# A change to a kernel

A Trainium2 kernel in raw Bass. Each change is traced through the code before it is run; then its result is given, and at the end why.

## The inputs

From the reference program:

~~~python
kernel_name = 'mk_gnn_resnorm_d4_gnn_r32_b8b70f'
~~~

The reference program's inputs, by name, type and shape:

~~~text
x: float32 [3125, 128]
src: int32 [100000]
dst: int32 [100000]
edge_weight: float32 [100000]
L0_gnn_W1: float32 [512, 128]
L0_gnn_b1: float32 [512]
L0_gnn_W2: float32 [128, 512]
L0_gnn_b2: float32 [128]
L1_gnn_W: float32 [128, 128]
L1_gnn_att_src: float32 [4, 32]
L1_gnn_att_dst: float32 [4, 32]
L1_gnn_bias: float32 [128]
L1_gnn_ln_w: float32 [128]
L1_gnn_ln_b: float32 [128]
L1_gnn_prelu_w: float32 [1]
L2_gnn_W: float32 [128, 128]
L2_gnn_att_l: float32 [1, 8, 16]
L2_gnn_att_r: float32 [1, 8, 16]
L2_gnn_W_res: float32 [128, 128]
L3_gnn_ln1_g: float32 [128]
L3_gnn_ln1_b: float32 [128]
L3_gnn_W: float32 [128, 128]
L3_gnn_att_src: float32 [4, 32]
L3_gnn_att_dst: float32 [4, 32]
L3_gnn_gat_b: float32 [128]
L3_gnn_ln2_g: float32 [128]
L3_gnn_ln2_b: float32 [128]
L3_gnn_w1: float32 [128, 256]
L3_gnn_b1: float32 [256]
L3_gnn_w2: float32 [256, 128]
L3_gnn_b2: float32 [128]
~~~

## The kernel

This version passes the check below. Parts that the changes do not touch are left out, as marked.

~~~python
from contextlib import ExitStack
import concourse.bass as bass
from concourse import mybir
F32 = mybir.dt.float32
I32 = mybir.dt.int32
ALU = mybir.AluOpType
ACT = mybir.ActivationFunctionType
AX = mybir.AxisListType
P = 128
N = 3125
E = 100000
F = 128
NODE_TILES = -(-N // P)
NPAD = NODE_TILES * P
# ... lines 15 to 34 stand in the diff
CW = 16
CUNITS_E = -(-EDGE_TILES // CB)
CWINS = -(-N // CW)
CHUNK = 28
CHUNKS = -(-(CUNITS_E + CWINS - 1) // CHUNK)
CUNITS = CHUNKS * CHUNK
# ... lines 41 to 49 stand in the diff
    def __init__(self, eng, sem):
        self.eng, self.sem, self.n = eng, sem, 0
    def __call__(self, ins):
        self.n += 1
        ins.then_inc(self.sem, 1)
        self.eng.wait_ge(self.sem, self.n)
def over(ap, shape):
    return ap.to_broadcast(shape)
class Net:
    pass
class Phase:
    used = []
# ... lines 62 to 68 left out
    def semaphore(self, name):
# ... lines 70 to 73 left out
def phase(nc, *names):
    ph = Phase(nc)
    return ph, [ph.semaphore(n) for n in names]
# ... lines 77 to 79 left out
    Phase.used = []
    nc.all_engine_barrier()
def allocate(nc, ctx, m):
    def sb(name, shape, dt=F32):
        return ctx.enter_context(nc.sbuf_tensor(name, shape, dt))
    m.iota = sb("iota_row", [P, P])
    m.ident = sb("identity", [P, P])
    m.x = sb("node_x", [P, NODE_TILES, F])
    m.tab = sb("node_table", [P, NODE_TILES, F + 8])
    m.acc = sb("node_sums", [P, NODE_TILES, F + 8])
    m.drel = sb("lane_dst_rel", [P, LANES])
    m.src = sb("lane_src", [P, LANES], I32)
# ... lines 92 to 98 stand in the diff
    m.rows_last = [sb(f"rows_{n}", [4, 2, GROUP + 1]) for n in ("spread", "ahead", "back")]
    m.rows_out = [sb(f"rows_{n}_out", [4, 2, GROUP]) for n in ("spread", "ahead", "back")]
    m.before = [sb(f"before_{n}", [P, 4]) for n in ("spread", "ahead", "back")]
    m.old_max = [sb(f"old_max{i}", [P, 4]) for i in range(2)]
    m.ratio = sb("rescale_ratio", [P, 8])
# ... lines 104 to 115 left out
    m.node_no = sb("node_number", [P, NODE_TILES])
    m.step_no = sb("step_number", [P, G], I32)
    m.step_tile = sb("step_edge_tile", [P, G], I32)
    m.step_base = sb("step_node_base", [P, G])
# ... lines 120 to 127 stand in the diff
    W = F + 8
    at = SLOTS * W
# ... lines 130 to 150 stand in the diff
    assert base + 3 * W <= 3 * 8 * LANES
    m.ps = [ctx.enter_context(nc.psum_tensor(f"psum{i}", [P, 1024], F32)) for i in range(4)]
    def dram(name, shape, dt=F32):
        return nc.dram_tensor(name, shape, dt, kind="Internal").ap()
    m.d_table = {H: dram(f"table_{H}", [NPAD, F + H]) for H in (0, 4, 8)}
    m.d_masks = dram("masks", [LANES, len(MASKS) * P], BF16)
    m.d_edge_w = dram("step_edge_weights", [LANES, P])
# ... lines 158 to 163 stand in the diff
    m.counts = [big[:, q * words:(q + 1) * words].bitcast(F16).rearrange("p (u c) -> p u c", c=CCOLS) for q in range(2)]
    at = 2 * words
# ... lines 166 to 172 left out
    third = NODE_TILES * F // 2
    m.parts = [lane[:, i * third:(i + 1) * third].bitcast(BF16).rearrange("p (j f) -> p j f", f=F) for i in range(3)]
    at = 3 * third
    m.key = lane[:, at:at + CB * CG * P // 2].bitcast(F16).rearrange("p (b n) -> p b n", b=CB)
    at += CB * CG * P // 2
    m.low = lane[:, at:at + CB * CG * P // 2].bitcast(F16).rearrange("p (b n) -> p b n", b=CB)
    assert at + CB * CG * P // 2 <= 8 * LANES
    m.agg = [t[:].rearrange("p j f -> p (j f)")[:, 0:NPAD + CW] for t in (m.acc, m.tab)]
VECTORS = ("L0_gnn_b2", "L1_gnn_att_src", "L1_gnn_att_dst", "L1_gnn_bias", "L1_gnn_ln_w", "L1_gnn_ln_b", "L1_gnn_prelu_w",
# ... lines 182 to 187 stand in the diff
def allocate_weights(nc, ctx, m, a):
    w = m.weights
# ... lines 190 to 198 stand in the diff
        w[layer + "_ext"] = ctx.enter_context(nc.sbuf_tensor("w_" + layer + "_ext", [P, F + 2 * H], F32))
def extend_weights(dve, chain, m):
    tmp = m.big[:, 0:F]
    for layer, H, att_src, att_dst in SCORED:
        ext, W = m.weights[layer + "_ext"], m.weights[layer + "_gnn_W"]
# ... lines 204 to 212 left out
    ph, (loaded, iota_done, zeroed) = phase(nc, "params_loaded", "iota_done", "zeroed")
# ... lines 214 to 247 left out
def step_tables(nc, m, a):
    T = EDGE_TILES
    rows = [m.big[:, i * T:(i + 1) * T] for i in range(6)]
    last_i, last_f, begin, begin_all, hit, spare = rows
    at = 6 * T
# ... lines 253 to 256 left out
    ph, (loaded, dve_step, spread, tiles_known, turned, stored) = phase(
        nc, "loaded", "dve_step", "rows_spread", "tiles_known", "j_turned", "j_stored")
# ... lines 259 to 261 left out
    with ph, nc.Block() as block:
# ... lines 263 to 271 left out
        def _(pe):
            pe.wait_ge(dve_step, 5)
            for row, out, n in ((begin, ps_begin, T), (last_f, ps_last, T)):
                for lo in range(0, n, 512):
                    hi = min(lo + 512, n)
# ... lines 277 to 303 left out
    T, JP, at = EDGE_TILES, NODE_TILES * P, 12 * LANES
# ... lines 305 to 309 left out
def step_edges(nc, m, a):
    rows_i, hit, tiles_before = pointer_buffers(m)
    tiles_int = m.pos_first
    def part(i):
        return m.big[:, i * LANES:(i + 1) * LANES].rearrange("p (g e) -> p g e", e=P)
    names = ("dst", "dst_before", "dst_after", "src")
    raw = {n: part(i).bitcast(I32) for i, n in enumerate(names)}
    dst, before, after, src, start, rel, valid, tmp = (part(4 + i) for i in range(8))
    at = 4 * 8 * LANES - len(MASKS) * LANES // 2
# ... lines 319 to 321 left out
    opened = m.arena[:, at - LANES - 9 * G:at - LANES - 8 * G]
# ... lines 323 to 331 stand in the diff
        @block.gpsimd
        def _(pool):
            for n in names:
                for g in range(G):
                    pool.indirect_dma_start(raw[n][:, g, :], None, a[n],
                                            bass.IndirectOffsetOnAxis(ap=m.step_tile[:, g:g + 1], axis=0)).then_inc(gathered, 16)
# ... lines 338 to 341 left out
            for j in range(NODE_TILES):
                pool.indirect_dma_start(rows_i[:, j, :], None, a["dst"],
                                        bass.IndirectOffsetOnAxis(ap=tiles_int[:, j:j + 1], axis=0)).then_inc(rows_in, 16)
            pool.wait_ge(rows_in, 16 * NODE_TILES)
        @block.sync
# ... lines 347 to 355 stand in the diff
            for g in range(G):
                pe.transpose(ps_rel[:, g * P:(g + 1) * P], rel[:, g, :], m.ident[:]).then_inc(turned, 1)
                pe.transpose(ps_src[:, g * P:(g + 1) * P], src[:, g, :], m.ident[:]).then_inc(turned, 1)
            for n, out in enumerate((ps_open, ps_open_back)):
                pe.wait_ge(open_known, n + 1)
# ... lines 361 to 367 left out
        def _(dve):
# ... lines 369 to 374 left out
            dve.tensor_copy(tiles_int[:], tiles_before).then_inc(tiles_known, 1)
            dve.wait_ge(gathered, 16 * len(names) * G)
            for n, out in zip(names, (dst, before, after, src)):
# ... lines 378 to 383 stand in the diff
            chain(dve.tensor_scalar(mask("cap"), valid, -0.5, -2.0 * NEG, ALU.add, ALU.mult))
# ... lines 385 to 408 left out
            dve.engine_nop().then_inc(masks_known, 1)
# ... lines 410 to 415 stand in the diff
            steps = lambda ps: ps[0:4, 0:STEPS].rearrange("p (g s) -> p g s", s=GROUP)
# ... lines 417 to 426 left out
def row_pointers(nc, m, a):
    JP = NODE_TILES * P
    rows_i, _, tiles_before = pointer_buffers(m)
    rows = m.big[:, 0:JP].rearrange("p (j e) -> p j e", e=P)
    at = JP
    in_tile, ptr, ptr_next, s0, s1, s2 = (m.big[:, at + i * NODE_TILES:at + (i + 1) * NODE_TILES] for i in range(6))
    at += 6 * NODE_TILES
    ptr_row, next_row, last = (m.big[:, at + i * P:at + (i + 1) * P] for i in range(3))
    ph, (dve_step, ptr_known, turned, row_known, stored, loaded, deg_known, root) = phase(
        nc, "dve_step", "ptr_known", "ptr_turned", "row_known", "ptr_stored",
        "next_loaded", "degree_known", "root_done")
# ... lines 438 to 508 left out
    ph, (step, known, done) = phase(nc, "dve_step", "act_input_known", "act_done")
    with ph, nc.Block(no_gpsimd_drain=True) as block:
# ... lines 511 to 517 left out
    at = 4 * EDGE_TILES
# ... lines 519 to 528 left out
    dst_i, src_i, rel, ok, high, tmp = (m.big[:, at + i * wide:at + (i + 1) * wide] for i in range(6))
# ... lines 530 to 636 left out
    hi, mid, lo = m.parts
# ... lines 638 to 642 left out
    ph, (turned, taken, cleared) = phase(nc, "own_turned", "own_taken", "odd_cleared")
    blocks = [(j, min(j + 8, NODE_TILES)) for j in range(0, NODE_TILES, 8)]
    with ph, nc.Block(no_gpsimd_drain=True) as block:
# ... lines 646 to 665 left out
def sum_bank(m, q):
    return m.ps[2 + q][:, 0:OUT_COLS]
# ... lines 668 to 678 left out
    to = m.agg[k % 2][:, bass.ds(j, CW)]
    dve.tensor_tensor(to, to, sum_bank(m, q)[:, k * CW:(k + 1) * CW], ALU.add).then_inc(summed, 1)
def count_product(pe, m, q, hi, produced):
    for part in range(3):
# ... lines 683 to 687 left out
    ph, (hot, unit_done, evacuated, stored0, stored1, produced, summed) = phase(
        nc, "onehots_done", "unit_counted", "unit_evacuated", "chunk_stored_0", "chunk_stored_1", "chunk_product", "unit_summed")
    stored = (stored0, stored1)
    def unit_bank(k):
        return m.ps[k % 4 // 2][:, k % 2 * 512:k % 2 * 512 + CCOLS]
    with ph, nc.Block(no_gpsimd_drain=True) as block:
# ... lines 694 to 770 left out
    ph, (loaded0, loaded1, produced, summed) = phase(nc, "chunk_loaded_0", "chunk_loaded_1", "chunk_product", "unit_summed")
    loaded = (loaded0, loaded1)
    with ph, nc.Block(no_gpsimd_drain=True) as block:
# ... lines 774 to 795 left out
    C = w1.shape[1] // P
# ... lines 797 to 801 left out
    ph, (ready, done, out_ready, out_copied) = phase(nc, "hidden_ready", "hidden_done", "out_ready", "out_copied")
    with ph, nc.Block(no_gpsimd_drain=True) as block:
# ... lines 804 to 838 left out
    ph, (turned, taken) = phase(nc, "dinv_turned", "dinv_taken")
    blocks = [(j, min(j + 8, NODE_TILES)) for j in range(0, NODE_TILES, 8)]
    with ph, nc.Block(no_gpsimd_drain=True) as block:
# ... lines 842 to 854 left out
    ph, (turned, taken) = phase(nc, "sums_turned", "sums_taken")
    blocks = [(j, min(j + 8, NODE_TILES)) for j in range(0, NODE_TILES, 8)]
    with ph, nc.Block(no_gpsimd_drain=True) as block:
# ... lines 858 to 870 left out
def gcn(nc, m, a):
    count_tables(nc, m, a)
    spread_dinv(nc, m)
    words = CHUNK * CCOLS // 2
    y, rest = (m.big[:, q * words:q * words + NPAD].rearrange("p (j f) -> p j f", f=F) for q in range(2))
# ... lines 876 to 884 left out
    late = m.big[:, 2 * words:2 * words + NPAD]
# ... lines 886 to 903 left out
def turn_into_sums_from(nc, m, y2):
    ph, (moved,) = phase(nc, "own_moved")
    late = m.big[:, CHUNK * CCOLS:CHUNK * CCOLS + NPAD].rearrange("p (j f) -> p j f", f=F)
    with ph, nc.Block(no_gpsimd_drain=True) as block:
# ... lines 908 to 912 left out
def attend(nc, m, H, a, weighted, self_loops):
    W = F + 8
    C = F // H
    HL = H // 2
    wide = H * GROUP
    ps_score, ps_coef = m.ps[0][:, 0:512], m.ps[0][:, 512:1024]
    ps_rows = [m.ps[1][0:4, i * P:(i + 1) * P] for i in (0, 0, 1)]
# ... lines 920 to 936 stand in the diff
        return range(b * U, min((b + 1) * U, REAL_STEPS))
    def blocks_of(g):
# ... lines 939 to 963 stand in the diff
                if g >= 2:
                    sp.wait_ge(group_scored, g - 1)
                own = slice(g * GROUP, (g + 1) * GROUP)
                for o in range(2):
                    half = slice(o * GROUP, (o + 1) * GROUP)
# ... lines 969 to 1011 stand in the diff
                    pe.wait_ge(scores_taken, g)
                pe.wait_ge(columns_taken, blocks_of(g)[-1] + 1)
# ... lines 1014 to 1025 stand in the diff
                        pe.matmul(ps_drop[:, o:H:2], over(m.select[:, o:o + 1], [P, P]), m.old_max[(g - 1) % 2][:, 0:HL],
                                  start=True, stop=False)
# ... lines 1028 to 1030 left out
                    last = blocks_of(g)[0]
                    pe.wait_ge(messages, last)
                    pe.wait_ge(tails, g)
                pe.wait_ge(exp_done, g + 1)
                for q in range(HL):
                    t = pe.transpose(ps_coef[:, q * P:(q + 1) * P], m.alpha[:, q, :], m.ident[:])
# ... lines 1037 to 1069 stand in the diff
                last, out = m.rows_last[SPREAD], m.rows_out[SPREAD]
                if g:
# ... lines 1072 to 1081 left out
                chain(dve.tensor_copy(m.before[SPREAD][:], ps_back[SPREAD]))
                for q in range(4):
# ... lines 1084 to 1090 stand in the diff
                chain(dve.tensor_tensor(alpha, ps_score[:, 0:wide].rearrange("p (q e) -> p q e", e=P), values[:, 0:HL, :], ALU.add))
                dve.engine_nop().then_inc(scores_taken, 1)
# ... lines 1093 to 1144 left out
                if g:
                    dve.wait_ge(ratio_known, g)
                    ratio = m.ratio[:, 0:H]
                    chain(dve.tensor_scalar(ratio, ratio, -1.0, m.open_hot[:, g:g + 1], ALU.add, ALU.mult))
# ... lines 1149 to 1159 stand in the diff
                at = b * U % GROUP
                rows = slots(b * U, n)[:, :, 0:F].rearrange("p s (h c) -> p s h c", c=C)
                coef = ps_coef.rearrange("p (h s) -> p s h", s=GROUP)[:, at:at + n, 0:H]
                dve.tensor_tensor(rows, rows, over(coef.unsqueeze(3), [P, n, H, C]), ALU.mult).then_inc(messages, 1)
            def onehot(b):
# ... lines 1165 to 1167 left out
                dve.tensor_tensor(m.onehot[b % 2][:, 0:n, :], over(counted.unsqueeze(1), [P, n, P]),
                                  over(m.drel[:, b * U:b * U + n].unsqueeze(2), [P, n, P]), ALU.is_equal).then_inc(hot, 1)
            def add_up(b):
                for k, s in enumerate(steps_of(b)):
                    if k % REGS == 0:
                        n = min(REGS, len(steps_of(b)) - k)
# ... lines 1174 to 1188 stand in the diff
                dve.wait_ge(tails, g + 1)
# ... lines 1190 to 1195 stand in the diff
                dve.wait_ge(summed, min((g + 1) * GROUP, REAL_STEPS))
# ... lines 1197 to 1200 left out
TURNS = NODE_TILES // BLK
# ... lines 1202 to 1224 left out
    chain(dve.scalar_tensor_tensor(out=r, in0=y, scalar=-0.5, in1=y, op0=ALU.mult, op1=ALU.mult))
    chain(dve.tensor_tensor(r, r, var, ALU.mult))
    chain(dve.scalar_tensor_tensor(out=r, in0=r, scalar=1.5, in1=y, op0=ALU.add, op1=ALU.mult))
# ... lines 1228 to 1231 left out
def sums_block(dve, chain, m, H, b, out, self_loops, eps):
# ... lines 1233 to 1241 stand in the diff
        chain(dve.tensor_tensor(own, own, over(m.alone[:, j].unsqueeze(2), [P, BLK, H]), ALU.add))
        chain(dve.scalar_tensor_tensor(out=den, in0=den, scalar=eps, in1=own, op0=ALU.add, op1=ALU.add))
        chain(dve.tensor_tensor(heads(out, H), heads(m.tab[:, j, 0:F], H), over(own.unsqueeze(3), wide), ALU.mult))
        chain(dve.tensor_tensor(out, out, src, ALU.add))
        src = out
# ... lines 1247 to 1251 left out
def node_stage(nc, m, H, w_ext, inp, steps, act_steps, w_res=None, self_loops=True):
    half = H // 2
    cols = BLK * P
    wide = F + 2 * H
# ... lines 1256 to 1264 stand in the diff
    per_block = 2 * len(parts) + (1 if w_res is not None else 0)
    def out(b, k):
        at = k // 3 * 512 + k % 3 * wide
        return m.ps[1 + b % 2][:, at:at + wide]
    def out_part(b, n):
        lo, hi = parts[n]
        return m.ps[1 + b % 2][:, n * 512:n * 512 + (hi - lo) * wide].rearrange("p (k f) -> p k f", f=wide)
    with ph, nc.Block(no_gpsimd_drain=True) as block:
        @block.vector
        def _(dve):
            chain = Chain(dve, dve_step)
            def scores(b):
                dve.wait_ge(tables, per_block * (b + 1))
                j = tiles_of(b)
                spread = m.spread[:, j, :].rearrange("p j (o q) -> p j q o", o=2)
                own = spread[:, :, half:2 * half, :]
                a_src = m.tab[:, j, F:F + H].rearrange("p j (q o) -> p j q o", o=2)
                score = m.inv[:, j, 0:H]
                chain(dve.tensor_tensor(score.rearrange("p j (q o) -> p j q o", o=2), a_src, spread[:, :, 0:half, :], ALU.add))
# ... lines 1284 to 1290 stand in the diff
                        continue
                    if i:
                        dve.wait_ge(act_done[i - 1], b + 1)
# ... lines 1294 to 1301 stand in the diff
                pe.wait_ge(ready, b + 1)
                if b:
                    pe.wait_ge(copied, b)
                for k in range(BLK):
# ... lines 1306 to 1313 stand in the diff
                    if w_res is not None:
                        t = pe.matmul(m.ps[3][:, k * P:(k + 1) * P], lhs, w_res[:], start=True, stop=True)
# ... lines 1316 to 1321 stand in the diff
                    if 0 <= b < TURNS:
                        act.wait_ge(step_done[i], b + 1)
                        to, of, func = act_step(b)
                        act.activation(to, of, func).then_inc(act_done[i], 1)
# ... lines 1326 to 1329 left out
                if c >= 2:
                    act.wait_ge(multiplied, c - 1)
                act.copy(turned_sb[c % 2], m.ps[0][:, 0:cols]).then_inc(copied, 1)
                act.wait_ge(multiplied, c + 1)
                for n, (lo, hi) in enumerate(parts):
                    j = slice(c * BLK + lo, c * BLK + hi)
# ... lines 1336 to 1343 stand in the diff
                sp.wait_ge(tables, per_block * (b + 1))
                j = tiles_of(b)
                sp.dma_start(m.d_table[H].rearrange("(j p) f -> p j f", p=P)[:, j, :], m.tab[:, j, 0:F + H]).then_inc(stored, 16)
            sp.wait_ge(stored, 16 * TURNS)
# ... lines 1348 to 1378 left out
        chain(dve.scalar_tensor_tensor(out=t_b, in0=t_b, scalar=0.0, in1=u_b, op0=ALU.max, op1=ALU.add))
# ... lines 1380 to 1395 left out
        chain(dve.scalar_tensor_tensor(out=o_b, in0=o_b, scalar=0.0, in1=t[:, j, :], op0=ALU.max, op1=ALU.add))
        chain(dve.scalar_tensor_tensor(out=o_b, in0=o_b, scalar=-1.0, in1=m.x[:, j, :], op0=ALU.add, op1=ALU.add))
# ... lines 1398 to 1414 left out
    C = 2
# ... lines 1416 to 1419 left out
    ph, (measured, rooted, summed, summed_rooted, ready, turned, copied, hidden, hidden_done, multiplied, finished, stored_ready, stored, dve_step) = phase(
        nc, "measured", "rooted", "sum_measured", "sum_rooted", "input_ready", "tiles_turned", "turned_copied", "hidden_ready", "hidden_done",
        "product_done", "product_taken", "block_finished", "output_stored", "dve_step")
    full = N // P
    with ph, nc.Block(no_gpsimd_drain=True) as block:
# ... lines 1425 to 1510 left out
    Phase.used, Phase.count = [], 0
# ... lines 1512 to 1519 left out
        summed = gcn(nc, m, a)
# ... lines 1521 to 1567 left out
~~~

## The check

Each version is built for the chip and then run in the instruction-level simulator with its race detector on. The run must end, and the outputs must be finite and agree with the reference within bounds. A version can fail by a data race, a semaphore race, a deadlock, NaN or inf, wrong values, a read of memory that it has not written, or a refusal by the build. The simulator fills memory that was never written with NaN and refuses most reads of bytes that still belong to an earlier tile.

## Change 1, to the kernel above

~~~diff
--- before.py
+++ after.py
@@ -15,20 +15,23 @@
 EDGE_TILES = -(-E // P)
 EPAD = EDGE_TILES * P
 REAL_STEPS = EDGE_TILES + NODE_TILES - 1
-U = 16
+U = 8
 REGS = 8
-PAIRS = -(-REAL_STEPS // (2 * U))
-STEPS = PAIRS * 2 * U
+GROUP = 64
+GROUPS = -(-REAL_STEPS // GROUP)
+STEPS = GROUPS * GROUP
 G = -(-STEPS // P)
 LANES = G * P
 NEG = -1.0e30
 SLOTS = 128
-GROUP = 64
-GROUPS = -(-REAL_STEPS // GROUP)
 BLOCKS = -(-REAL_STEPS // U)
 PER_BANK = 3
 BLOCK_BANKS = -(-U // PER_BANK)
-SUM_BANKS = 5
+AIDED = 6
+MIDDLE = NODE_TILES * P // 2
+HOTS = 5
+AHEAD_HOTS = 5
+PART_HOTS = (3, 2, 3, 2, 3, 2, 3, 2)
 MASKS = ("keep", "reset_ahead", "reset_back", "nostart", "closed_ahead", "closed_back", "cap", "end")
 BLK = 5
 CB = 4
@@ -41,9 +44,10 @@
 CG = -(-CUNITS // P)
 CCOLS = NODE_TILES * CW
 DEPTH = 4
-ARENA = 31312
+ARENA = 32896
 F16 = mybir.dt.float16
 BF16 = mybir.dt.bfloat16
+assert AHEAD_HOTS + sum(PART_HOTS) == NODE_TILES and len(PART_HOTS) * U == GROUP and AIDED % PER_BANK == 0
 assert CHUNKS % 2 == 0 and CHUNK % DEPTH == 0 and EDGE_TILES % 2 == 0
 assert NODE_TILES % BLK == 0 and EDGE_TILES % 2 == 0 and STEPS <= LANES and GROUPS * GROUP == STEPS
 class Chain:
@@ -92,7 +96,15 @@
     m.jrow = sb("step_node_tile", [1, LANES], I32)
     m.arena = sb("work", [P, ARENA])
     m.big = m.arena[:, 0:3 * 8 * LANES]
-    m.count_row = m.arena[:, ARENA - EDGE_TILES:ARENA]
+    late = 4 * 8 * LANES + 8 * P + 9 * P
+    m.count_row = m.arena[:, late:late + EDGE_TILES]
+    late += EDGE_TILES
+    m.cj_row = m.arena[0:1, late:late + CG * P].bitcast(I32)
+    late += CG * P
+    m.iota_cols = m.arena[:, late:late + CCOLS // 2].bitcast(F16)
+    late += CCOLS // 2
+    m.src_rows = m.arena[:, late:late + LANES // 2].bitcast(F16).rearrange("p (g e) -> p g e", e=P)
+    assert late + LANES // 2 <= ARENA
     m.row_keep = sb("row_keep", [4, GROUPS, GROUP + 1])
     m.row_ahead = sb("row_ahead", [4, GROUPS, GROUP + 1])
     m.row_back = sb("row_back", [4, GROUPS, GROUP + 1])
@@ -120,8 +132,8 @@
     m.step_carry = sb("step_carry", [P, G, 8])
     m.idx_row = sb("step_j_rows", [8, P], I32)
     m.j_regs = [nc.vector.alloc_register(f"unit_j{k}") for k in range(REGS)]
-    m.cj_row = sb("count_unit_col", [1, CG * P], I32)
-    m.iota_cols = sb("iota_cols", [P, CCOLS], F16)
+    m.tile_low = sb("node_number_middle", [P, NODE_TILES])
+    m.low_tile = sb("middle_node_number", [P, NODE_TILES])
     m.b2_col = sb("b2_column", [P, 1])
     m.weights = {}
     big = m.big
@@ -130,21 +142,28 @@
     m.ring = m.arena[:, 0:at].rearrange("p (s f) -> p s f", f=W)
     m.onehot = [m.arena[:, at + h * U * P:at + (h + 1) * U * P].rearrange("p (u d) -> p u d", d=P) for h in range(2)]
     at += 2 * U * P
-    m.raw = [m.arena[:, at + h * 8 * P:at + (h + 1) * 8 * P] for h in range(2)]
-    at += 16 * P
+    m.raw = m.arena[:, at:at + 8 * P]
+    at += 8 * P
     words = len(MASKS) * P // 2
     m.masks = [m.arena[:, at + h * words:at + (h + 1) * words].bitcast(BF16).rearrange("p (m e) -> p m e", e=P) for h in range(2)]
     at += 2 * words
     m.edge_w = [m.arena[:, at + h * P:at + (h + 1) * P] for h in range(2)]
     at += 2 * P
-    m.values = [m.arena[:, at + h * 4 * P:at + (h + 1) * 4 * P].rearrange("p (q e) -> p q e", e=P) for h in range(2)]
-    at += 8 * P
-    m.alpha, m.ahead, m.back = (m.arena[:, at + h * 4 * P:at + (h + 1) * 4 * P].rearrange("p (q e) -> p q e", e=P) for h in range(3))
-    at += 12 * P
+    m.values, m.alpha, m.ahead, m.back = (m.arena[:, at + h * 4 * P:at + (h + 1) * 4 * P].rearrange("p (q e) -> p q e", e=P) for h in range(4))
+    at += 16 * P
     m.lane = m.arena[:, at:at + 4 * P]
     at += 4 * P
-    m.acc_odd = m.arena[:, at:at + NODE_TILES * W].rearrange("p (j f) -> p j f", f=W)
-    assert at + NODE_TILES * W <= ARENA
+    words = NODE_TILES * W // 2
+    m.thirds = [m.arena[:, at + i * words:at + (i + 1) * words].bitcast(BF16).rearrange("p (j f) -> p j f", f=W) for i in range(3)]
+    at += 3 * words
+    words = AIDED * P // 2
+    m.aid_rows = [m.arena[:, at + h * words:at + (h + 1) * words].bitcast(F16) for h in range(2)]
+    at += 2 * words
+    m.aid_far = [m.arena[:, at + h * words:at + (h + 1) * words].bitcast(F16) for h in range(2)]
+    at += 2 * words
+    m.aid_hot = [m.arena[:, at + h * words:at + (h + 1) * words].bitcast(BF16) for h in range(HOTS)]
+    at += HOTS * words
+    assert at <= ARENA
     base = 6 * BLK * P
     W = NODE_TILES * F
     m.node = [big[:, base + i * W:base + (i + 1) * W].rearrange("p (j f) -> p j f", f=F) for i in range(3)]
@@ -158,6 +177,7 @@
     m.d_spread = dram("spread", [LANES * P + NPAD, 8])
     m.d_j = dram("step_j", [G, P], I32)
     m.d_ptr = dram("row_ptr", [NPAD + 1, 1])
+    m.d_src_rows = dram("source_rows", [LANES, P], F16)
     m.d_cj = dram("count_unit_cols", [CG, P], I32)
     m.d_count = dram("counts", [CHUNKS, P, CHUNK * CCOLS], F16)
     words = CHUNK * CCOLS // 2
@@ -182,6 +202,8 @@
            "L2_gnn_att_l", "L2_gnn_att_r", "L3_gnn_ln1_g", "L3_gnn_ln1_b", "L3_gnn_att_src", "L3_gnn_att_dst", "L3_gnn_gat_b",
            "L3_gnn_ln2_g", "L3_gnn_ln2_b", "L3_gnn_b2")
 PLAIN = ("L0_W1T", "L0_b1T", "L1_gnn_W", "L2_gnn_W", "L2_gnn_W_res", "L3_gnn_W", "L3_gnn_w1", "L3_b1T")
+EARLY = ("L1_gnn_att_src", "L1_gnn_att_dst", "L2_gnn_att_l", "L2_gnn_att_r", "L3_gnn_att_src", "L3_gnn_att_dst",
+         "L1_gnn_W", "L2_gnn_W", "L3_gnn_W")
 CHUNKED = ("L0_W2T", "L3_gnn_w2")
 SCORED = (("L1", 4, "L1_gnn_att_src", "L1_gnn_att_dst"), ("L2", 8, "L2_gnn_att_l", "L2_gnn_att_r"),
           ("L3", 4, "L3_gnn_att_src", "L3_gnn_att_dst"))
@@ -190,9 +212,13 @@
     late = 4 * 8 * LANES
     w["L0_W1T"] = m.arena[:, late:late + 4 * P]
     w["L0_W2T"] = m.arena[:, late + 4 * P:late + 8 * P].rearrange("p (c f) -> p c f", f=F)
-    assert late + 8 * P <= ARENA
+    late += 8 * P
+    for n in EARLY:
+        w[n] = m.arena[:, late:late + P]
+        late += P
+    assert late <= 4 * 8 * LANES + 17 * P
     for n in VECTORS + PLAIN:
-        if n not in ("L0_gnn_b2", "L0_W1T"):
+        if n not in ("L0_gnn_b2", "L0_W1T") + EARLY:
             w[n] = ctx.enter_context(nc.sbuf_tensor("w_" + n, [P, a[n].shape[1]], F32))
     w["L3_gnn_w2"] = ctx.enter_context(nc.sbuf_tensor("w_L3_gnn_w2", [P, 2, F], F32))
     for layer, H, _, _ in SCORED:
@@ -323,9 +349,9 @@
     assert at - LANES - 9 * G >= 3 * 8 * LANES
     def mask(name):
         return masks[:, :, MASKS.index(name), :]
-    ph, (gathered, dve_step, rel_known, open_known, turned, tiles_known, rows_in, weights_in, masks_known, stored) = phase(
+    ph, (gathered, dve_step, rel_known, open_known, turned, tiles_known, rows_in, weights_in, masks_known, rows_known, stored) = phase(
         nc, "edges_gathered", "dve_step", "rel_known", "open_known", "edges_turned", "tiles_known", "rows_gathered",
-        "weights_gathered", "masks_known", "masks_stored")
+        "weights_gathered", "masks_known", "source_rows_known", "masks_stored")
     ps_rel, ps_src, ps_open, ps_open_back = m.ps
     ps_opened = m.ps[0]
     with ph, nc.Block() as block:
@@ -347,9 +373,11 @@
         def _(sp):
             sp.wait_ge(weights_in, 16 * G)
             sp.dma_start(m.d_edge_w.rearrange("(g p) e -> p g e", p=P), weights).then_inc(stored, 16)
+            sp.wait_ge(rows_known, 1)
+            sp.dma_start(m.d_src_rows.rearrange("(g p) e -> p g e", p=P), m.src_rows).then_inc(stored, 16)
             sp.wait_ge(masks_known, 1)
             sp.dma_start(m.d_masks.rearrange("(g p) e -> p g e", p=P), masks.rearrange("p g n e -> p g (n e)")).then_inc(stored, 16)
-            sp.wait_ge(stored, 32)
+            sp.wait_ge(stored, 48)
         @block.tensor
         def _(pe):
             pe.wait_ge(rel_known, 1)
@@ -378,6 +406,7 @@
                 chain(dve.tensor_copy(out, raw[n]))
             chain(dve.tensor_tensor(rel, dst, over(m.step_base[:].unsqueeze(2), [P, G, P]), ALU.subtract))
             dve.engine_nop().then_inc(rel_known, 1)
+            dve.tensor_scalar(m.src_rows, src, -float(MIDDLE), None, ALU.add).then_inc(rows_known, 1)
             chain(dve.tensor_scalar(valid, rel, 0.0, None, ALU.is_ge))
             chain(dve.tensor_scalar(tmp, rel, float(P), None, ALU.is_lt))
             chain(dve.tensor_tensor(valid, valid, tmp, ALU.mult))
@@ -410,6 +439,8 @@
             dve.wait_ge(turned, 3 * G)
             chain(dve.tensor_scalar(carry, over(after[:, :, 0:1], [P, G, 8]), NEG, None, ALU.mult))
             dve.engine_nop().then_inc(open_known, 1)
+            chain(dve.tensor_scalar(m.tile_low[:], m.node_no[:], -float(MIDDLE), None, ALU.add))
+            chain(dve.tensor_scalar(m.low_tile[:], m.tile_low[:], -1.0, None, ALU.mult))
             chain(dve.tensor_copy(m.drel[:], ps_rel[:, 0:LANES]))
             chain(dve.tensor_copy(m.src[:], ps_src[:, 0:LANES]))
             dve.engine_nop().then_inc(open_known, 1)
@@ -920,17 +951,20 @@
     ps_back = [m.ps[1][:, 2 * P + i * 4:2 * P + i * 4 + 4] for i in range(3)]
     ps_drop = m.ps[1][:, 2 * P + 16:2 * P + 16 + H]
     counted = m.ps[1][:, 3 * P:4 * P]
+    ps_aid = [m.ps[3][:, t // PER_BANK * 512 + t % PER_BANK * W:][:, 0:F + H] for t in range(AIDED)]
     SPREAD, AHEAD, BACK = range(3)
     names = ("masks_in_0", "masks_in_1", "spread_in_0", "spread_in_1", "spread_scanned", "spread_turned", "spread_carried",
              "spread_back", "columns_taken", "scores_turned", "scores_taken", "maxima_scanned", "maxima_turned", "maxima_carried",
              "maxima_back", "maxima_known", "drop_known", "drop_clipped", "ratio_known", "exponents_known", "own_known", "own_masked",
              "exp_done", "own_done", "coefs_turned", "tails_done", "messages_done", "onehot_done", "product_done", "sum_done",
-             "group_scored", "cleared", "dve_step")
+             "group_scored", "cleared", "aid_rows_in_0", "aid_rows_in_1", "far_known", "aid_hot_act", "aid_hot_dve", "hot_used", "aid_taken",
+             "dve_step")
     ph, (masks_in0, masks_in1, spread_in0, spread_in1, spread_scanned, spread_turned, spread_carried, spread_back, columns_taken,
          scores_turned, scores_taken, maxima_scanned, maxima_turned, maxima_carried, maxima_back, maxima_known, drop_known, drop_clipped,
          ratio_known, exponents, own_known, own_masked, exp_done, own_done, coefs_turned, tails, messages, hot, product, summed,
-         group_scored, cleared, dve_step) = phase(nc, *names)
+         group_scored, cleared, aid_rows_in0, aid_rows_in1, far_known, hot_act, hot_dve, hot_used, aid_taken, dve_step) = phase(nc, *names)
     masks_in, spread_in = (masks_in0, masks_in1), (spread_in0, spread_in1)
+    aid_rows_in = (aid_rows_in0, aid_rows_in1)
     rows_in = [ph.semaphore(f"rows_in_{b}") for b in range(SLOTS // U)]
     loads = 4 if weighted else 2
     def steps_of(b):
@@ -939,25 +973,51 @@
         return range(g * GROUP // U, min((g + 1) * GROUP // U, BLOCKS))
     def slots(lo, n):
         return m.ring[:, lo % SLOTS:lo % SLOTS + n, :]
-    def sum_bank(u):
-        return u // U * BLOCK_BANKS + u % U // PER_BANK
-    def bank_end(n):
-        lo = n // BLOCK_BANKS * U
-        return min(lo + min((n % BLOCK_BANKS + 1) * PER_BANK, U), REAL_STEPS)
-    def sum_slot(u):
-        bank = 3 + sum_bank(u) % SUM_BANKS
-        at = bank % 2 * 512 + u % U % PER_BANK * W
+    def gathered(b):
+        return steps_of(b)[AIDED if b * U % GROUP == 0 else 0:]
+    def landed(b):
+        per_round = U - AIDED if b * U % GROUP == 0 else U
+        return 16 * (b * U // SLOTS * per_round + len(gathered(b)))
+    def bank_end(s):
+        lo = s // U * U
+        return min(lo + min((s % U // PER_BANK + 1) * PER_BANK, U), REAL_STEPS)
+    def sum_slot(s):
+        bank = 3 + s % U // PER_BANK
+        at = bank % 2 * 512 + s % U % PER_BANK * W
         return m.ps[bank // 2][:, at:at + W]
+    by_dve = set()
+    part_of = []
+    for n in PART_HOTS:
+        lo = part_of[-1][-1] + 1 if part_of else AHEAD_HOTS
+        part_of.append(range(lo, lo + n))
+        by_dve.add(part_of[-1][-1])
+    def made_by_dve(g, hi):
+        return hi % 2 == 1 if g == 0 else hi in by_dve
+    def made(g, hi):
+        return sum(made_by_dve(k, h) == made_by_dve(g, hi) for k in range(g + 1) for h in range(NODE_TILES if k < g else hi + 1))
+    def hot_of(g, hi):
+        return m.aid_hot[(g * NODE_TILES + hi) % HOTS]
+    def wait_for_hot(eng, g, hi):
+        n = g * NODE_TILES + hi
+        if n >= HOTS:
+            eng.wait_ge(hot_used, n - HOTS + 1)
+        if n == g * NODE_TILES or g == 0 or hi in by_dve:
+            eng.wait_ge(aid_rows_in[g % 2], 16 * (g // 2 + 1))
+    def hot_on_dve(dve, g, hi):
+        wait_for_hot(dve, g, hi)
+        odd = lambda view: view.rearrange("p (a e) -> p a e", a=3)
+        dve.tensor_scalar(odd(hot_of(g, hi)), odd(m.aid_rows[g % 2]), m.tile_low[:, hi:hi + 1], None, ALU.is_equal).then_inc(hot_dve, 1)
     def halves(view):
         return view.rearrange("p (o s) -> p o s", o=2)
     with ph, nc.Block() as block:
         @block.gpsimd
         def _(pool):
-            for s in range(REAL_STEPS):
-                if s >= SLOTS and s % U == 0:
-                    pool.wait_ge(product, min(s + U, REAL_STEPS) - SLOTS)
-                pool.indirect_dma_start(m.ring[:, s % SLOTS, 0:F + H], None, m.d_table[H],
-                                        bass.IndirectOffsetOnAxis(ap=m.src[:, s:s + 1], axis=0)).then_inc(rows_in[s % SLOTS // U], 16)
+            for b in range(BLOCKS):
+                if b * U >= SLOTS:
+                    pool.wait_ge(product, min((b + 1) * U, REAL_STEPS) - SLOTS)
+                for s in gathered(b):
+                    pool.indirect_dma_start(m.ring[:, s % SLOTS, 0:F + H], None, m.d_table[H],
+                                            bass.IndirectOffsetOnAxis(ap=m.src[:, s:s + 1], axis=0)).then_inc(rows_in[s % SLOTS // U], 16)
         @block.sync
         def _(sp):
             for g in range(GROUPS):
@@ -969,43 +1029,89 @@
                     sp.dma_start(m.masks[g % 2][half].rearrange("p n e -> p (n e)"), m.d_masks[own, :]).then_inc(masks_in[g % 2], 16)
                     if weighted:
                         sp.dma_start(m.edge_w[g % 2][half], m.d_edge_w[own, :]).then_inc(masks_in[g % 2], 16)
+                if g >= 2:
+                    sp.wait_ge(hot_used, (g - 1) * NODE_TILES)
+                sp.dma_start(m.aid_rows[g % 2], m.d_src_rows[own.start:own.start + AIDED, :].rearrange("(a s) e -> a (s e)", a=1)
+                             .to_broadcast([P, AIDED * P])).then_inc(aid_rows_in[g % 2], 16)
                 if g == 0:
                     sp.wait_ge(m.scattered, 16 * NODE_TILES)
-                if g >= 2:
-                    sp.wait_ge(spread_scanned, g - 1)
+                else:
+                    sp.wait_ge(spread_scanned, g)
                 for o in range(2):
                     half = slice(o * GROUP, (o + 1) * GROUP)
-                    sp.dma_start(m.raw[g % 2][half], m.d_spread[0:LANES * P, :].rearrange("(s e) h -> s (e h)", e=P)[own, :]
+                    sp.dma_start(m.raw[half], m.d_spread[0:LANES * P, :].rearrange("(s e) h -> s (e h)", e=P)[own, :]
                                  ).then_inc(spread_in[g % 2], 16)
         @block.scalar
         def _(act):
+            far = [0]
+            def hot_on_act(g, hi):
+                wait_for_hot(act, g, hi)
+                away = m.aid_far[far[0] % 2]
+                act.activation(away, m.aid_rows[g % 2], ACT.Abs, bias=m.low_tile[:, hi:hi + 1]).then_inc(far_known, 1)
+                far[0] += 1
+                act.wait_ge(far_known, far[0])
+                act.activation(hot_of(g, hi), away, ACT.Relu, bias=1.0, scale=-1.0).then_inc(hot_act, 1)
+            def take_aided(g):
+                act.wait_ge(hot_used, (g + 1) * NODE_TILES)
+                if g >= 2:
+                    act.wait_ge(product, (g - 2) * GROUP + AIDED)
+                for n in range(AIDED // PER_BANK):
+                    rows = slots(g * GROUP + n * PER_BANK, PER_BANK)[:, :, 0:F + H]
+                    act.copy(rows, m.ps[3][:, n * 512:n * 512 + PER_BANK * W].rearrange("p (s f) -> p s f", f=W)[:, :, 0:F + H]).then_inc(aid_taken, 1)
+                act.wait_ge(aid_taken, (g + 1) * (AIDED // PER_BANK))
+            for hi in range(0, NODE_TILES, 2):
+                hot_on_act(0, hi)
+            take_aided(0)
+            for hi in range(AHEAD_HOTS):
+                hot_on_act(1, hi)
             for g in range(GROUPS):
                 if g:
                     act.wait_ge(scores_turned, g)
                 for b in blocks_of(g):
                     n = len(steps_of(b))
                     at = b * U % GROUP
-                    act.wait_ge(rows_in[b % (SLOTS // U)], 16 * (U * (b * U // SLOTS) + n))
+                    act.wait_ge(rows_in[b % (SLOTS // U)], landed(b))
                     act.copy(m.lane[:, 0:wide].rearrange("p (h s) -> p s h", s=GROUP)[:, at:at + n, :],
                              slots(b * U, n)[:, :, F:F + H]).then_inc(columns_taken, 1)
                 act.wait_ge(exponents, g + 1)
                 act.activation(m.alpha[:, 0:HL, :], m.alpha[:, 0:HL, :], ACT.Exp).then_inc(exp_done, 1)
                 if self_loops:
                     act.wait_ge(own_known, g + 1)
-                    own = m.values[g % 2][:, HL:2 * HL, :]
+                    own = m.values[:, HL:2 * HL, :]
                     act.activation(own, own, ACT.Exp).then_inc(own_done, 1)
                 if g:
                     act.wait_ge(drop_clipped, g)
                     act.activation(m.ratio[:, 0:H], m.ratio[:, 0:H], ACT.Exp).then_inc(ratio_known, 1)
                 act.wait_ge(coefs_turned, g + 1)
                 act.copy(slots(g * GROUP, GROUP)[:, :, F:W], ps_coef.rearrange("p (h s) -> p s h", s=GROUP)).then_inc(tails, 1)
+                if g + 1 < GROUPS:
+                    for hi in range(AHEAD_HOTS, NODE_TILES):
+                        if hi not in by_dve:
+                            hot_on_act(g + 1, hi)
+                    take_aided(g + 1)
+                if g + 2 < GROUPS:
+                    for hi in range(AHEAD_HOTS):
+                        hot_on_act(g + 2, hi)
         @block.tensor
         def _(pe):
+            def aid(g, his):
+                if g >= GROUPS:
+                    return
+                for hi in his:
+                    pe.wait_ge(hot_dve if made_by_dve(g, hi) else hot_act, made(g, hi))
+                    if hi == 0 and g:
+                        pe.wait_ge(aid_taken, g * (AIDED // PER_BANK))
+                    for part, third in enumerate(m.thirds):
+                        for k in range(AIDED):
+                            mm = pe.matmul(ps_aid[k], hot_of(g, hi)[:, k * P:(k + 1) * P], third[:, hi, 0:F + H],
+                                           start=(hi == 0 and part == 0 and k % PER_BANK == 0), stop=(hi == NODE_TILES - 1 and part == 2 and k % PER_BANK == PER_BANK - 1))
+                    mm.then_inc(hot_used, 1)
             def turn_spread(g):
                 pe.wait_ge(spread_scanned, g + 1)
-                pe.transpose(ps_rows[SPREAD], m.values[g % 2][:, :, P - 1], m.ident[:]).then_inc(spread_turned, 1)
+                pe.transpose(ps_rows[SPREAD], m.values[:, :, P - 1], m.ident[:]).then_inc(spread_turned, 1)
                 pe.wait_ge(spread_carried, g + 1)
                 pe.transpose(ps_back[SPREAD], m.rows_out[SPREAD][:].rearrange("p o s -> p (o s)"), m.ident[0:4, 0:4]).then_inc(spread_back, 1)
+            aid(0, range(NODE_TILES))
             turn_spread(0)
             for g in range(GROUPS):
                 if g:
@@ -1014,12 +1120,15 @@
                 for q in range(HL):
                     t = pe.transpose(ps_score[:, q * P:(q + 1) * P], m.lane[:, q * P:(q + 1) * P], m.ident[:])
                 t.then_inc(scores_turned, 1)
+                aid(g + 1, range(0, 2))
                 pe.wait_ge(maxima_scanned, g + 1)
                 pe.transpose(ps_rows[AHEAD][0:HL], m.ahead[:, 0:HL, P - 1], m.ident[:])
                 pe.transpose(ps_rows[BACK][0:HL], m.back[:, 0:HL, 0], m.ident[:]).then_inc(maxima_turned, 1)
+                aid(g + 1, range(2, 3))
                 pe.wait_ge(maxima_carried, g + 1)
                 pe.transpose(ps_back[AHEAD][:, 0:HL], m.rows_out[AHEAD][0:HL].rearrange("p o s -> p (o s)"), m.ident[0:HL, 0:HL])
                 pe.transpose(ps_back[BACK][:, 0:HL], m.rows_out[BACK][0:HL].rearrange("p o s -> p (o s)"), m.ident[0:HL, 0:HL]).then_inc(maxima_back, 1)
+                aid(g + 1, range(3, AHEAD_HOTS))
                 if g:
                     pe.wait_ge(maxima_known, g + 1)
                     for o in range(2):
@@ -1037,33 +1146,33 @@
                 if self_loops:
                     pe.wait_ge(own_masked, g + 1)
                     for q in range(HL, 2 * HL):
-                        t = pe.transpose(ps_coef[:, q * P:(q + 1) * P], m.values[g % 2][:, q, :], m.ident[:])
+                        t = pe.transpose(ps_coef[:, q * P:(q + 1) * P], m.values[:, q, :], m.ident[:])
                 t.then_inc(coefs_turned, 1)
                 for b in blocks_of(g):
                     pe.wait_ge(messages, b + 1)
                     pe.wait_ge(tails, g + 1)
                     pe.wait_ge(hot, b + 1)
                     for s in steps_of(b):
-                        if s % U % PER_BANK == 0 and sum_bank(s) >= SUM_BANKS:
-                            pe.wait_ge(summed, bank_end(sum_bank(s) - SUM_BANKS))
+                        if s % U % PER_BANK == 0 and s >= U:
+                            pe.wait_ge(summed, bank_end(s - U))
                         pe.matmul(sum_slot(s), m.onehot[b % 2][:, s % U, :], m.ring[:, s % SLOTS, :],
                                   start=True, stop=True).then_inc(product, 1)
+                    aid(g + 1, part_of[b * U % GROUP // U])
                 if g + 1 < GROUPS:
                     turn_spread(g + 1)
         @block.vector
         def _(dve):
             chain = Chain(dve, dve_step)
-            sums = (m.acc, m.acc_odd)
             full = [P, HL, P]
             def mask(g, name):
                 return m.masks[g % 2][:, MASKS.index(name), :]
             def spread(g):
-                values = m.values[g % 2]
+                values = m.values
                 dve.wait_ge(masks_in[g % 2], 16 * loads * (g // 2 + 1))
                 dve.wait_ge(spread_in[g % 2], 32 * (g // 2 + 1))
                 for o in range(2):
                     half = slice(o * GROUP, (o + 1) * GROUP)
-                    data = m.raw[g % 2].rearrange("p (e h) -> p h e", h=8)[half]
+                    data = m.raw.rearrange("p (e h) -> p h e", h=8)[half]
                     for q in range(4):
                         chain(dve.tensor_tensor_scan(values[half, q, :], mask(g, "keep")[half], data[:, o * 4 + q, :], 0.0, ALU.mult, ALU.add))
                 dve.engine_nop().then_inc(spread_scanned, 1)
@@ -1084,7 +1193,7 @@
                     chain(dve.scalar_tensor_tensor(out=values[:, q, :], in0=mask(g, "nostart"), scalar=m.before[SPREAD][:, q:q + 1],
                                                    in1=values[:, q, :], op0=ALU.mult, op1=ALU.add))
             def score(g):
-                values = m.values[g % 2]
+                values = m.values
                 alpha, ahead, back = m.alpha[:, 0:HL, :], m.ahead[:, 0:HL, :], m.back[:, 0:HL, :]
                 own = values[:, HL:2 * HL, :] if self_loops else None
                 dve.wait_ge(scores_turned, g + 1)
@@ -1149,11 +1258,10 @@
                     chain(dve.tensor_scalar(ratio, ratio, 1.0, None, ALU.add))
                     dve.load(m.j_regs[0:1], m.jrow[0:1, g * GROUP:g * GROUP + 1])
                     j = dve.snap(m.j_regs[0], min_val=0, max_val=NODE_TILES - 1)
-                    for n, to in enumerate(sums):
-                        rows = to[:, bass.ds(j, 1), 0:F].rearrange("p a (h c) -> p (a h) c", h=H)
-                        chain(dve.tensor_tensor(rows, rows, over(ratio.unsqueeze(2), [P, H, C]), ALU.mult))
-                        rows = to[:, bass.ds(j, 1), F:F + H].rearrange("p a h -> p (a h)")
-                        chain(dve.tensor_tensor(rows, rows, ratio, ALU.mult))
+                    rows = m.acc[:, bass.ds(j, 1), 0:F].rearrange("p a (h c) -> p (a h) c", h=H)
+                    chain(dve.tensor_tensor(rows, rows, over(ratio.unsqueeze(2), [P, H, C]), ALU.mult))
+                    rows = m.acc[:, bass.ds(j, 1), F:F + H].rearrange("p a h -> p (a h)")
+                    chain(dve.tensor_tensor(rows, rows, ratio, ALU.mult))
                 dve.engine_nop().then_inc(group_scored, 1)
             def message(b):
                 n = len(steps_of(b))
@@ -1174,15 +1282,16 @@
                         dve.load(m.j_regs[0:n], m.jrow[0:1, s:s + n])
                     j = dve.snap(m.j_regs[k % REGS], min_val=0, max_val=NODE_TILES - 1)
                     if k % PER_BANK == 0:
-                        dve.wait_ge(product, bank_end(sum_bank(s)))
-                    if s >= 2:
-                        dve.wait_ge(summed, s - 1)
-                    to = sums[s % 2][:, bass.ds(j, 1), :].rearrange("p a f -> p (a f)")
+                        dve.wait_ge(product, bank_end(s))
+                    if s:
+                        dve.wait_ge(summed, s)
+                    to = m.acc[:, bass.ds(j, 1), :].rearrange("p a f -> p (a f)")
                     dve.tensor_tensor(to, to, sum_slot(s), ALU.add).then_inc(summed, 1)
-            dve.memset(sums[0][:], 0.0).then_inc(cleared, 1)
-            dve.memset(sums[1][:], 0.0).then_inc(cleared, 1)
+            dve.memset(m.acc[:], 0.0).then_inc(cleared, 1)
             dve.tensor_copy(counted, m.iota[:]).then_inc(cleared, 1)
-            dve.wait_ge(cleared, 3)
+            dve.wait_ge(cleared, 2)
+            for hi in range(1, NODE_TILES, 2):
+                hot_on_dve(dve, 0, hi)
             spread(0)
             for g in range(GROUPS):
                 score(g)
@@ -1190,6 +1299,8 @@
                 for b in blocks_of(g):
                     message(b)
                     onehot(b)
+                    if g + 1 < GROUPS:
+                        hot_on_dve(dve, g + 1, part_of[b * U % GROUP // U][-1])
                     if b > blocks_of(g)[0]:
                         add_up(b - 1)
                 add_up(blocks_of(g)[-1])
@@ -1233,9 +1344,7 @@
     j = tiles_of(b)
     C = F // H
     wide = [P, BLK, H, C]
-    acc, odd = m.acc[:, j, :], m.acc_odd[:, j, :]
-    used = F + (2 * H if self_loops else H)
-    chain(dve.tensor_tensor(acc[:, :, 0:used], acc[:, :, 0:used], odd[:, :, 0:used], ALU.add))
+    acc = m.acc[:, j, :]
     den, src = acc[:, :, F:F + H], acc[:, :, 0:F]
     if self_loops:
         own = acc[:, :, F + H:F + 2 * H]
@@ -1256,9 +1365,10 @@
     turned_sb = [m.big[:, q * cols:(q + 1) * cols] for q in range(2)]
     parts = ((0, 3), (3, BLK))
     last = len(steps) - 1
-    ph, (ready, turned, copied, multiplied, tables, spread_known, stored, dve_step) = phase(
+    ph, (ready, turned, copied, multiplied, tables, spread_known, stored, high_taken, rest_known, middle_taken, thirds_known, dve_step) = phase(
         nc, "input_ready", "tiles_turned", "turned_copied", "product_done", "table_copied",
-        "spread_known", "table_stored", "dve_step")
+        "spread_known", "table_stored", "high_taken", "rest_known", "middle_taken", "thirds_known", "dve_step")
+    high, middle, low = (third[:, :, 0:F + H] for third in m.thirds)
     step_done = [ph.semaphore(f"step_done_{i}") for i in range(last)]
     act_done = [ph.semaphore(f"act_done_{i}") for i in range(last)]
     m.scattered = ph.semaphore("nodes_scattered")
@@ -1284,7 +1394,18 @@
                 chain(dve.scalar_tensor_tensor(out=score, in0=score, scalar=0.2, in1=score, op0=ALU.mult, op1=ALU.max))
                 chain(dve.tensor_copy(own, score.rearrange("p j (q o) -> p j q o", o=2)))
                 dve.engine_nop().then_inc(spread_known, 1)
-            for wave in range(TURNS + last + 1):
+            def rest(b):
+                dve.wait_ge(high_taken, len(parts) * (b + 1))
+                for n, (lo, hi) in enumerate(parts):
+                    j = slice(b * BLK + lo, b * BLK + hi)
+                    product = out_part(b, n)[:, :, 0:F + H]
+                    dve.tensor_tensor(product, product, high[:, j, :], ALU.subtract).then_inc(rest_known, 1)
+            def lowest(b):
+                dve.wait_ge(middle_taken, len(parts) * (b + 1))
+                for n, (lo, hi) in enumerate(parts):
+                    j = slice(b * BLK + lo, b * BLK + hi)
+                    dve.tensor_tensor(low[:, j, :], out_part(b, n)[:, :, 0:F + H], middle[:, j, :], ALU.subtract).then_inc(thirds_known, 1)
+            for wave in range(TURNS + last + 2):
                 for i, step in enumerate(steps):
                     b = wave - i
                     if not 0 <= b < TURNS:
@@ -1294,8 +1415,13 @@
                     step(dve, chain, b)
                     dve.engine_nop().then_inc(ready if i == last else step_done[i], 1)
                 b = wave - last - 1
-                if self_loops and b >= 0:
-                    scores(b)
+                if 0 <= b < TURNS:
+                    if self_loops:
+                        scores(b)
+                    rest(b)
+                if b >= 1:
+                    lowest(b - 1)
+            dve.wait_ge(thirds_known, len(parts) * TURNS)
         @block.tensor
         def _(pe):
             for b in range(TURNS):
@@ -1306,8 +1432,10 @@
                     t = pe.transpose(m.ps[0][:, k * P:(k + 1) * P], inp[:, b * BLK + k, :], m.ident[:])
                 t.then_inc(turned, 1)
                 pe.wait_ge(copied, b + 1)
-                if b >= (2 if w_res is None else 1):
-                    pe.wait_ge(tables, per_block * (b - (1 if w_res is None else 0)))
+                if b >= 1 and w_res is not None:
+                    pe.wait_ge(tables, per_block * b)
+                if b >= 2:
+                    pe.wait_ge(thirds_known, len(parts) * (b - 1))
                 for k in range(BLK):
                     lhs = turned_sb[b % 2][:, k * P:(k + 1) * P]
                     t = pe.matmul(out(b, k), lhs, w_ext[:], start=True, stop=True)
@@ -1316,6 +1444,11 @@
                 t.then_inc(multiplied, 1)
         @block.scalar
         def _(act):
+            def middles(b):
+                act.wait_ge(rest_known, len(parts) * (b + 1))
+                for n, (lo, hi) in enumerate(parts):
+                    j = slice(b * BLK + lo, b * BLK + hi)
+                    act.copy(middle[:, j, :], out_part(b, n)[:, :, 0:F + H]).then_inc(middle_taken, 1)
             for wave in range(TURNS + last):
                 for i, act_step in enumerate(act_steps):
                     b = wave - i
@@ -1336,8 +1469,13 @@
                     act.copy(m.tab[:, j, 0:F + H], out_part(c, n)[:, :, 0:F + H]).then_inc(tables, 1)
                     act.copy(m.spread[:, j, :].rearrange("p j (o q) -> p j q o", o=2)[:, :, 0:half, :],
                              out_part(c, n)[:, :, F + H:wide].rearrange("p j (q o) -> p j q o", o=2)).then_inc(tables, 1)
+                for n, (lo, hi) in enumerate(parts):
+                    act.copy(high[:, c * BLK + lo:c * BLK + hi, :], out_part(c, n)[:, :, 0:F + H]).then_inc(high_taken, 1)
+                if c:
+                    middles(c - 1)
                 if w_res is not None:
                     act.copy(m.x[:, tiles_of(c), :], m.ps[3][:, 0:cols].rearrange("p (k f) -> p k f", f=F)).then_inc(tables, 1)
+            middles(TURNS - 1)
         @block.sync
         def _(sp):
             for b in range(TURNS):
~~~

### Trace

1. Hunks in order.
- Constants: U 16→8; AIDED=6, MIDDLE=1600, HOTS=5, PART_HOTS; ARENA 32896.
- Arena tail: count_row, cj_row, iota_cols, src_rows. tile_low and low_tile are added.
- attend layout: one raw, one values, thirds, aid_rows, aid_far, aid_hot; acc_odd goes.
- DRAM d_src_rows; EARLY weights go into the arena.
- step_edges: rows_known, a third store, tile_low/low_tile.
- attend: ps_aid in ps[3] (banks 6, 7), new semaphores, sum banks 3 to 5, Pool by block, SP, ACT, PE and DVE parts.
- sums_block drops odd; node_stage builds the thirds with four new semaphores.

2. Sizes. NODE_TILES=25, EDGE_TILES=782, REAL_STEPS=806, GROUPS=13, STEPS=832, LANES=896, BLOCKS=101. 5+20=25, 8*8=64 and 6%3=0 satisfy the new assert. attend arena: ring 17408, onehot 19456, raw 20480, masks 21504, edge_w 21760, values to back 23808, lane 24320, thirds +3*1700=29420, aid_rows 30188, aid_far 30956, aid_hot +5*384=32876, below 32896. Tail: 28672+2176=30848, +782=31630, +512=32142, +200=32342, +448=32790. Both asserts hold. SBUF growth: +6336 for the arena and +200 for node numbers, against -2048, -800 and -4608: it shrinks.

3. Do new aliases collide in time? EARLY occupies 29696 to 30848, beside L0_W1T/W2T and under aid_rows and aid_far. `extend_weights` folds W and att into the separately allocated `_ext`, and node_stage multiplies by `w_ext`. The call site is not printed, but step_edges stays below 28672, and src_rows begins at 32342. m.parts ends at 26304 and overlaps thirds, but belongs to the earlier gcn. The order of the top-level calls is largely left out; nothing printed contradicts it.

4. Source rows. src is copied under chain, then `dve.tensor_scalar(m.src_rows, src, -float(MIDDLE)...)` writes F16. Valid nodes give -1600..1599, all exact in F16. SP waits rows_known, and all three stores are awaited by `sp.wait_ge(stored, 48)`. Row g*128+p is step g*128+p, matching `own.start:own.start + AIDED`. tile_low = node-1600, low_tile its negation, so the DVE test `is_equal` and the ACT form Relu(1-|src-node|) are the same one-hot. For large distances F16 rounds but stays above 1. The output is exactly 0 or 1 in bf16.

5. PSUM of the aid. ps_aid[k] starts at k//3*512 + k%3*136; three use 408 columns of a bank. start is set only at hi=0, part=0, k=0 or 3. By the Trainium skill's PSUM page, start clears the whole bank's bits, so k=1,2 find clear bits and overwrite, then accumulate. The columns are disjoint. This is its permitted idiom. Operands are bf16, the output fp32.

6. Hot production order. part_of = 5-7, 8-9, 10-12, 13-14, 15-17, 18-19, 20-22, 23-24; by_dve={7,9,12,14,17,19,22,24}. Group 0: ACT makes evens (13), DVE odds (12). Later ACT makes 0-4, 5, 6, 8, 10, 11 and so on, increasing, so `made` matches each producer's count. `mm.then_inc(hot_used, 1)` fires once per hi. Overwriting slot n%5 waits for hot_used n-4, which means hot n-5 is consumed.

7. Could DVE's hot wait deadlock with PE? Group 0, making group 1. Block 0: hi=7, n=32, waits 28; hots 0-4 of group 1 are multiplied before PE's blocks. Block 1: hi=9 waits 30, also met. Block 2: hi=12 waits 33, needing hi=7; PE does 5-7 after block 0, with no later DVE work. Block 3 waits 35, after PE block 1, which needs add_up(0), issued at DVE block 1. Block 7: hi=24, n=49, waits 45, so hi=19, after PE block 5; that needs add_up(4), issued at DVE block 5. ACT's own hots 5, 6, 8... need consumption at least five behind. No cycle. Group 12's aid(13) returns, and DVE and ACT are guarded by `g + 1 < GROUPS`.

8. ACT and SP cycle? For g'=3, SP waits group_scored 2, masks, hot_used 50, then loads aid_rows. ACT wants these at the end of its g=1 pass, after tails 2 and `take_aided(2)`, whose hot_used wait needs DVE's one-hots made after score(1), so score(1) is past. SP's preceding wait was spread_scanned 2, met before score(1). aid_rows[1] of group 1 was fully read when hot_used reached 50. Closes.

9. Taking aided rows. take_aided(g) waits hot_used 25(g+1), and for g=2 product 6, so ring slots 0..5 of group 0 are finished. It ends with `act.wait_ge(aid_taken, ...)`: 2 per group. PE's next hi=0 waits aid_taken 2g before clearing banks 6 and 7. DVE message waits only tails, but ACT reaches tails after its aid_taken and landed waits, so both kinds of row are ordered.

10. Gather counts. b=0: steps 6, 7, landed 32. b=16: rows_in[0], 16*(1*2+2)=64, matching two per round. b=100: steps 800-805 on rows_in[4], six full rounds: 16*(48+6)=864. Pool's product wait at b=16 is 8. Correct.

11. Sums. Banks 3, 4, 5 hold s%8 = 0-2, 3-5, 6-7. PE at s=8 waits summed 3, at 11 waits 6, at 14 waits 8; DVE at s=6 waits product 8; at s=804 bank_end is 806. One acc: `if s: dve.wait_ge(summed, s)` orders consecutive adds, and the ratio step runs after the group's final summed wait. Dropping the odd half agrees in sums_block, the clear count (2) and the rescale.

12. Single raw and values. SP refills raw after spread_scanned g, incremented after chained scans. values are rewritten by spread(g+1), whose call is in a left-out part; PE's turn_spread(g+1) follows the blocks. If DVE's call follows its blocks likewise, tails already implies coefs_turned and all readers are finished.

13. node_stage. ACT copies table, spread, then high; DVE subtracts in place in PSUM (one PSUM input, fp32 output). Is the table read over before that write? high_taken is on a later ACT copy, and the Trainium skill calls ScalarE's queue strict FIFO. It fires after both high parts, and ACT does not touch that bank until rest_known. middle and low follow through middle_taken. PE reuses ps[1+b%2] at b=2 after thirds_known 2. With w_res, tables 5b still guards ps[3].

14. Wave cycle? ACT wave w runs middles(c-1), needing rest in DVE wave w; DVE wave w needs only ACT wave w-1: high, act_done, middles. PE at b needs lowest(b-2), in DVE wave b+last. The last wave, TURNS+last+1, does lowest(4) after the trailing `middles(TURNS - 1)`. Acyclic.

15. Does a padding row poison the one-hot product? Tile 24 has 75 padding partitions, and 0*NaN would spread. acc is cleared whole and eps enters the denominator; the zeroing of x is left out. The table was already computed and stored for all NPAD rows. No printed line makes those rows nonfinite.

16. Weighing: no fault follows. Residual risk is in padding rows and hidden aliasing. The riskiest new access is ACT's copy of the aided sums into the ring, closed by `act.wait_ge(hot_used, (g + 1) * NODE_TILES)`, the product wait, and PE's aid_taken wait. Three bf16 parts keep about 24 bits. The forecast is a pass.

Verdict before the run: it passes the check (chance of passing: 77 in 100).

### Result

The version passed the check. It also gave the right result on a Trainium2 chip.

## Why change 1 passed

A near version deadlocked:

~~~text
DeadlockException: Deadlock detected!
simulate(): machine quiescent with 40 timeline(s) still parked — deadlock:
  core 0 I-14242: parked on SemWait { wait: SyncWait { sync_type: semaphore, id: 143, ant_name: Some("product_done_124"), wait_mode: sem_ge_imm, wait_value: Some(8), wait_reg: None }, receive_overhead_ns: 8 }
  core 0 I-16173: parked on SemWait { wait: SyncWait { sync_type: semaphore, id: 119, ant_name: Some("spread_scanned_100"), wait_mode: sem_ge_imm, wait_value: Some(1), wait_reg: None }, receive_overhead_ns: 0 }
[cut]
~~~

From that version to this one:

~~~diff
--- before.py
+++ after.py
@@ -1105,5 +1105,5 @@
                         for k in range(AIDED):
                             mm = pe.matmul(ps_aid[k], hot_of(g, hi)[:, k * P:(k + 1) * P], third[:, hi, 0:F + H],
-                                           start=(hi == 0 and part == 0 and k % PER_BANK == 0), stop=(hi == NODE_TILES - 1 and part == 2))
+                                           start=(hi == 0 and part == 0 and k % PER_BANK == 0), stop=(hi == NODE_TILES - 1 and part == 2 and k % PER_BANK == PER_BANK - 1))
                     mm.then_inc(hot_used, 1)
             def turn_spread(g):
@@ -1112,6 +1112,6 @@
                 pe.wait_ge(spread_carried, g + 1)
                 pe.transpose(ps_back[SPREAD], m.rows_out[SPREAD][:].rearrange("p o s -> p (o s)"), m.ident[0:4, 0:4]).then_inc(spread_back, 1)
+            aid(0, range(NODE_TILES))
             turn_spread(0)
-            aid(0, range(NODE_TILES))
             for g in range(GROUPS):
                 if g:
~~~

The place that could most easily break is the start of `attend`. DVE makes the odd one-hots of group 0 before it calls `spread(0)`, and only five slots exist (`HOTS = 5`). hi=1 and 3 need no slot wait. hi=5 waits `hot_used` ≥ 1, and only PE's `aid` raises that semaphore. Here `aid(0, range(NODE_TILES))` stands before `turn_spread(0)`: PE consumes each one-hot, DVE reaches hi=23 (wait 19), then runs `spread(0)`, and `spread_scanned` reaches 1.

The near version called `turn_spread(0)` first. PE then waited for `spread_scanned` ≥ 1, while DVE, ahead of its scan, waited for `hot_used` ≥ 1: a cycle. The message prints that wait on `spread_scanned_100` with value 1. It likely belongs to PE, though SP waits for the same value at g=1. The wait for `product_done_124` ≥ 8 fits Pool at b=16, min(136, 806) − 128 = 8, a downstream victim. DVE's wait is not in the printed part.

The near version also differs in its `stop` flags. They touch no semaphore, so they cannot make this cycle; their own effect is not run. The deciding rule comes from the code: an engine's wait blocks its later instructions, so each queue's order must allow the other's progress.

The trace in hindsight. The forecast was right. No step's conclusion is false, but one number in step 4 is: valid nodes end at 3124 - 1600 = 1524, and 1599 is reached only by the padded node numbers; both are exact in F16. The decisive start-up was not traced: step 7 opens with "Group 0, making group 1", after group 0's own one-hots, and never sets DVE's hi=5 wait (`hot_used` ≥ 1) against PE's order of `aid(0, ...)` and `turn_spread(0)`. Step 6 gives the slot rule this needs. Step 7's later counts (28, 30, 33, 35, 45) recount correctly. Step 12 rests on the left-out call of `spread(g+1)`, step 14 on ACT's left-out `c`, and steps 3 and 15 partly on left-out calls and the zeroing of x. The pass settles those doubts for this version; the correct result on the chip agrees.

To carry over. When a change adds a small ring of buffers filled by two engines, trace the first fill before the main loop: for the first producer that must wait for a free slot, check that the consumer's queue reaches its consuming instructions before any wait on that producer's later work.
